# A change to a kernel

A Trainium2 kernel in raw Bass. Each change is traced through the code before it is run; then its result is given, and at the end why.

## The inputs

From the reference program:

~~~python
kernel_name = 'mk_perceiver_d2_seqx_r4_3bd6bf'
~~~

The reference program's inputs, by name, type and shape:

~~~text
x: float32 [1, 128, 256]
ctx_1024: float32 [1, 12544, 256]
mask_BxS2_bk0: bool [1, 12544]
L0_xattn_Wq: float32 [256, 1024]
L0_xattn_Wkv: float32 [256, 2048]
L0_xattn_Wo: float32 [1024, 256]
L0_xattn_bo: float32 [256]
L0_attn_alpha: float32 []
L0_attn_Wq: float32 [256, 256]
L0_attn_bq: float32 [256]
L0_attn_Wk: float32 [256, 256]
L0_attn_bk: float32 [256]
L0_attn_Wv: float32 [256, 256]
L0_attn_bv: float32 [256]
L0_attn_W_o: float32 [16, 16, 16]
L0_attn_Wfc: float32 [256, 256]
L0_attn_bfc: float32 [256]
L0_ffn_Wg: float32 [256, 8]
L0_ffn_bg: float32 [8]
L0_ffn_W1: float32 [8, 256, 512]
L0_ffn_b1: float32 [8, 512]
L0_ffn_W2: float32 [8, 512, 256]
L0_ffn_b2: float32 [8, 256]
L1_xattn_W: float32 [256, 256]
L1_xattn_b: float32 [256]
L1_attn_W_xproj: float32 [256, 96]
L1_attn_W_dt: float32 [64, 256]
L1_attn_b_dt: float32 [256]
L1_attn_A_log: float32 [256, 16]
L1_attn_D: float32 [256]
L1_ffn_gate_w: float32 [32, 256]
L1_ffn_gate_bias: float32 [32]
L1_ffn_expert_gate: float32 [32, 128, 256]
L1_ffn_expert_up: float32 [32, 128, 256]
L1_ffn_expert_down: float32 [32, 256, 128]
L1_ffn_shared_gate: float32 [256, 256]
L1_ffn_shared_up: float32 [256, 256]
L1_ffn_shared_down: float32 [256, 256]
~~~

## The kernel

This version passes the check below. Parts that the changes do not touch are left out, as marked.

~~~python
from contextlib import ExitStack
import concourse.bass as bass
from concourse import mybir
F32 = mybir.dt.float32
F32R = mybir.dt.float32r
BF16 = mybir.dt.bfloat16
I32 = mybir.dt.int32
U8 = mybir.dt.uint8
ALU = mybir.AluOpType
ACT = mybir.ActivationFunctionType
AX_X = mybir.AxisListType.X
P = 128
D = 256
KT = D // P
EPS = 1e-5
BIG = 1e30
NT = 7
CK = NT * P
HK = CK // 2
H0, DH0 = 16, 64
H1, DH1 = 16, 16
HPT = P // DH1
E0, F0 = 8, 512
E1, F1 = 32, 128
NS1 = 2
EA = E1 + NS1
GR, TG, TE = 4, 2, 8
NST, DTR = 16, 64
def build(nc, t, out):
    with ExitStack() as top:
        def sb(name, shape, dt=F32, ctx=top):
            return ctx.enter_context(nc.sbuf_tensor(name, shape, dt))
        ps = top.enter_context(nc.psum_tensor("ps", [P, 8, 512], F32))
        named = {}
        def sem(name):
            if name not in named:
                named[name] = top.enter_context(nc.semaphore(name))
            return named[name]
        count = {}
        def link(eng, ins, name):
            count[name] = count.get(name, 0) + 1
            ins.then_inc(sem(name), 1)
            eng.wait_ge(sem(name), count[name])
        v = {}
        def keep(name, shape, dt=F32):
            v[name] = sb(name, shape, dt)
            return v[name]
        res = keep("res", [P, D])
        xn = keep("xn", [P, D])
        xnT = keep("xnT", [P, KT, P])
        st6 = keep("st6", [P, 6])
        mv = keep("mv", [P, 2])
        vare = keep("vare", [P, 1])
        minus_half = keep("minus_half", [P, 1])
        rstd = keep("rstd", [P, 1])
        ident = keep("ident", [P, P])
        keep("ones", [P, P])
        keep("row0", [P, P])
        keep("tri", [P, P])
        keep("hmask", [P, HPT])
        keep("below", [P, E1, E1])
        keep("disti", [P, 2, P], I32)
        keep("dist", [P, P])
        keep("brow", [1, 3 * D])
        for name in ("aq", "ak", "av", "afc"):
            keep(name, [P, KT, D])
        keep("awo", [P, KT, DH1])
# ... lines 68 to 84 stand in the diff
            link(dve, nc.vector.bn_stats(st6[:, :], res[:, :]), "norm_chain")
            link(dve, nc.vector.bn_aggr(mv[:, :], st6[:, :]), "norm_chain")
            nc.vector.tensor_scalar(vare[:, :], mv[:, 1:2], EPS, None, ALU.add).then_inc(sem("var_ready"), 1)
            dve.wait_ge(sem("rstd_ready"), n + 1)
            nc.vector.tensor_scalar(xn[:, :], res[:, :], mv[:, 0:1], rstd[:, 0:1], ALU.subtract,
                                    ALU.mult).then_inc(sem("xn_ready"), 1)
            dve.wait_ge(sem("xn_turned"), n + 1)
            nc.vector.tensor_copy(xnT[:, :, :], ps[:, 7, 0:D].rearrange("p (k q) -> p k q", k=KT)).then_inc(
                sem("xnT_ready"), 1)
        def norm_pool(pool, n):
            pool.wait_ge(sem("var_ready"), n + 1)
            nc.gpsimd.tensor_tensor(rstd[:, :], vare[:, :], minus_half[:, :], ALU.pow).then_inc(sem("rstd_ready"), 1)
        def norm_tensor(pe, n):
            pe.wait_ge(sem("xn_ready"), n + 1)
            for k in range(KT):
                mm = nc.tensor.transpose(ps[:, 7, k * P:(k + 1) * P], xn[:, k * P:(k + 1) * P], ident[:, :])
            mm.then_inc(sem("xn_turned"), 1)
# ... lines 102 to 107 stand in the diff
                v["d_raw0"] = sb("d_raw0", [P, KT, CK], F32, second)
                for name, width in (("d_cTh", CK), ("d_cTl", CK), ("d_wxh", D), ("d_wxl", D)):
                    v[name] = sb(name, [P, KT, width], F32R, second)
                with ExitStack() as first:
                    v["w1"] = sb("w1", [P, KT, E0, F0], F32, first)
                    v["w2"] = sb("w2", [P, E0 * F0 // P, D], F32, first)
                    v["b1"] = sb("b1", [P, E0 * F0 // P], F32, first)
                    stage_band(nc, t, sb, sem, link, ps, norms, v)
                    stage_mix0(nc, t, sb, sem, link, ps, norms, v)
                stage_relu_context(nc, t, sb, sem, link, ps, norms, v)
            v["wu"] = sb("wu", [P, KT, EA * F1], F32, experts)
            v["wd"] = sb("wd", [P, EA, D], F32, experts)
            stage_scan(nc, t, sb, sem, link, ps, norms, v)
            stage_mix1(nc, t, sb, sem, link, ps, norms, v)
            finish(nc, sem, res, out, 6)
def finish(nc, sem, res, out, stages):
    with nc.Block() as block:
        @block.sync
        def _(sp):
            sp.wait_ge(sem("res_ready"), stages)
            sp.dma_start(out[:, :], res[:, :]).then_inc(sem("out_stored"), 16)
            sp.wait_ge(sem("out_stored"), 16)
def by_pair(x):
    return x[:, :, :].rearrange("p (m s) q -> p m s q", s=2)
def q_ps(ps):
    return ps[:, 0:2, :].rearrange("p b (m q) -> p (b m) q", q=P)
def stage_context(nc, t, sb, sem, link, ps, norms, v):
    norm_vector, norm_pool, norm_tensor = norms
    res, xnT, ident, ones = v["res"], v["xnT"], v["ident"], v["ones"]
    chunks = t["ctxT"].shape[0]
    steps = H0 * chunks
    AHEAD = 5
    RING = 2
    HG = 8
    SCALE = DH0 ** -0.5
    W = H0 * DH0
    WG = HG * DH0
    PAIRS = H0 // 2
    v_steps = [u for u in range(steps - HG) if u % HG < NT]
    VS = len(v_steps)
    with ExitStack() as keep:
        U = sb("U", [P, H0, P], F32, keep)
        den = sb("den", [P, H0], F32, keep)
        rden = sb("rden", [P, H0], F32, keep)
        qh = sb("qh", [P, H0, P], F32R, keep)
        ql = sb("ql", [P, H0, P], F32R, keep)
        K = sb("K", [P, 2 * RING, CK], F32R, keep)
        cTh = [sb(f"cTh{i}", [P, KT, CK], F32R, keep) for i in range(2)]
        cTl = [sb(f"cTl{i}", [P, KT, CK], F32R, keep) for i in range(2)]
# ... lines 157 to 163 stand in the diff
        al = sb("al", [P, 4], F32, keep)
        rs = sb("rs", [P, 4], F32, keep)
        wkh = sb("wkh", [P, KT, W], F32R, keep)
        wkl = sb("wkl", [P, KT, W], F32R, keep)
        wvh = sb("wvh", [P, KT, W], F32R, keep)
        wvl = sb("wvl", [P, KT, W], F32R, keep)
        with ExitStack() as at_end:
            wo = sb("wo", [P, PAIRS, D], F32, at_end)
            oT = sb("oT", [P, PAIRS, P], F32, at_end)
        V0 = sb("V0", [P, NT, HG, P], F32R, keep)
        with ExitStack() as at_start:
            wq = sb("wq", [P, KT, W], F32, at_start)
            wk = sb("wk", [P, KT, W], F32, at_start)
            wv = sb("wv", [P, KT, W], F32, at_start)
        V = [V0, sb("V1", [P, NT, HG, P], F32R, keep)]
        S = [ps[:, 2 * i:2 * i + 2, 0:HK] for i in range(2)]
        turned = ps[:, 4:6, :].rearrange("p b n -> p (b n)")
        pT_ps = turned[:, 0:CK].rearrange("p (t q) -> p t q", q=P)
        O_ps = turned[:, CK:CK + P]
        OT_ps = ps[:, 6, 0:2 * P]
        halves = (slice(0, DH0), slice(DH0, P))
        left, right = slice(0, WG), slice(WG, W)
        def piece_bank(p):
            return 4 + p % 4 if p < AHEAD else 7
        def first_bank(i):
            return (5, 6, 7, 6, 7, 6, 7)[i]
        def key_slot(h):
            return 2 * ((h // 2) % RING) + h % 2
        def piece_of(p, s):
            return key_slot(2 * (p // 2) + s), slice((p % 2) * HK, (p % 2 + 1) * HK)
        def v_high(g, i):
            return V[g % 2][:, i, :, 0:DH0]
        def v_low(g, i):
            return V[g % 2][:, i, :, DH0:P]
        def by_head(x):
            return x.rearrange("p (h c) -> p h c", c=DH0)
        with nc.Block() as block:
            @block.sync
            def _(sp):
# ... lines 203 to 220 left out
                sp.wait_ge(sem("pv_done"), steps - HG)
# ... lines 222 to 224 left out
            def _(pool):
                def split_context(c):
                    b = c % 2
                    pool.wait_ge(sem("rawT_in"), 16 * (c + 1))
                    if c >= 2:
                        pool.wait_ge(sem("piece_done"), H0 * (c - 1))
# ... lines 231 to 239 left out
                def split_values(j):
                    g, i = j // NT + 1, j % NT
                    pool.wait_ge(sem("vraw_ready"), j + 1)
# ... lines 243 to 245 left out
                    else:
                        pool.wait_ge(sem("pv_done"), HG * (g - 1))
                    link(pool, nc.gpsimd.tensor_copy(v_high(g, i), by_head(Vraw[:, j % 2, :])), "pool_chain")
                    nc.gpsimd.tensor_tensor(v_low(g, i), by_head(Vraw[:, j % 2, :]), v_high(g, i).bitcast(F32),
                                            ALU.subtract).then_inc(sem("v_split"), 1)
# ... lines 251 to 273 left out
                nc.gpsimd.affine_select(out=v["below"][:, :, :], in_=v["below"][:, :, :], compare_op=ALU.is_gt,
                                        fill=0.0, base=0, pattern=[[1, E1], [-1, E1]], channel_multiplier=0)
# ... lines 276 to 278 left out
                for u in range(steps - HG):
                    if u % HG < NT:
                        split_values(v_steps.index(u))
                    if u % H0 == H0 - 1 and u // H0 + 2 < chunks:
                        split_context(u // H0 + 2)
            @block.scalar
            def _(act):
                act.wait_ge(sem("q_done"), 1)
                for s in range(2):
                    for d in range(2):
                        nc.scalar.activation(by_pair(qh)[halves[d], :, s, :], q_ps(ps)[halves[s]], ACT.Copy,
                                             scale=SCALE).then_inc(sem("qh_ready"), 1)
                def high_parts(p):
                    act.wait_ge(sem("piece_done"), p + 1)
                    if p // 2 >= RING:
                        act.wait_ge(sem("scores_done"), 2 * (p // 2 - RING) + 2)
                    for s in range(2):
                        slot, cols = piece_of(p, s)
                        nc.scalar.copy(K[halves[s], slot, cols], ps[halves[s], piece_bank(p), 0:HK]).then_inc(
                            sem("kh_ready"), 1)
                def exp_step(u):
                    par, h, b = (u // H0) % 2, u % H0, u % 4
                    act.wait_ge(sem("max_done"), u + 1)
                    if u >= 4:
                        act.wait_ge(sem("u_added"), u - 3)
                    nc.scalar.activation(al[:, b:b + 1], nm[:, 1 - par, h:h + 1], ACT.Exp,
                                         bias=nm[:, par, h:h + 1], scale=-1.0)
                    nc.scalar.activation(prob[:, :, :], S[u % 2], ACT.Exp, bias=nm[:, par, h:h + 1],
                                         scale=1.0, accum_out=rs[:, b:b + 1]).then_inc(sem("exp_done"), 1)
                for p in range(AHEAD):
                    high_parts(p)
                    if p == 2:
                        for s in range(2):
                            act.wait_ge(sem("ql_ready"), s + 1)
                            nc.scalar.copy(by_pair(ql)[halves[1 - s], :, s, :],
                                           by_pair(ql)[halves[s], :, s, :].bitcast(F32)).then_inc(sem("ql_doubled"), 1)
                for i in range(NT):
                    act.wait_ge(sem("v_done"), i + 1)
                    nc.scalar.copy(v_high(0, i), by_head(ps[:, first_bank(i), :])).then_inc(sem("first_vh"), 1)
# ... lines 318 to 333 stand in the diff
                        act.wait_ge(sem("heads_turned"), 1)
                        nc.scalar.copy(oT[:, 0:4, :].rearrange("p m q -> p (m q)"), ps[:, 7, :]).then_inc(sem("oT_ready"), 1)
                act.wait_ge(sem("heads_turned"), 2)
                nc.scalar.copy(oT[:, 4:7, :].rearrange("p m q -> p (m q)"), ps[:, 7, 0:3 * P]).then_inc(sem("oT_ready"), 1)
                act.wait_ge(sem("heads_turned"), 3)
                nc.scalar.copy(oT[:, 7, :], ps[:, 4, 0:P]).then_inc(sem("oT_ready"), 1)
            @block.vector
            def _(dve):
                nc.vector.memset(U[:, :, :].rearrange("p h c -> p (h c)"), 0.0)
                nc.vector.memset(den[:, :], 0.0)
                link(dve, nc.vector.memset(nm[:, :, :].rearrange("p a h -> p (a h)"), BIG), "post_chain")
                dve.wait_ge(sem("x_in"), 16)
                norm_vector(dve, 0)
                def split_key_weight(part, n):
                    dve.wait_ge(sem("wk_in"), 16 * n)
                    nc.vector.tensor_copy(wkh[:, :, part], wk[:, :, part]).then_inc(sem("wk_split"), 1)
                    dve.wait_ge(sem("wk_split"), 2 * n - 1)
                    nc.vector.tensor_tensor(wkl[:, :, part], wk[:, :, part], wkh[:, :, part].bitcast(F32),
                                            ALU.subtract).then_inc(sem("wk_split"), 1)
                def low_parts(p):
                    dve.wait_ge(sem("kh_ready"), 2 * p + 2)
                    for s in range(2):
                        slot, cols = piece_of(p, s)
                        ins = nc.vector.tensor_tensor(K[halves[1 - s], slot, cols], ps[halves[s], piece_bank(p), 0:HK],
                                                      K[halves[s], slot, cols].bitcast(F32), ALU.subtract)
                    ins.then_inc(sem("kl_ready"), 1)
                def max_step(u):
                    par, h = (u // H0) % 2, u % H0
                    dve.wait_ge(sem("max_done"), u)
                    dve.wait_ge(sem("scores_done"), u + 1)
                    nc.vector.tensor_reduce(nmx[:, :], S[u % 2], mybir.AxisListType.XY, ALU.max,
                                            negate=True).then_inc(sem("chunk_max"), 1)
                    dve.wait_ge(sem("chunk_max"), u + 1)
                    nc.vector.tensor_scalar(nm[:, par, h:h + 1], nmx[:, :], nm[:, 1 - par, h:h + 1], None,
                                            ALU.min).then_inc(sem("max_done"), 1)
                def add_parts(u):
                    dve.wait_ge(sem("pv_done"), u + 1)
                    nc.vector.tensor_reduce(osb[:, :], OT_ps.rearrange("p (a q) -> p q a", a=2), AX_X,
# ... lines 372 to 378 stand in the diff
                    h = 2 * m
                    dve.wait_ge(sem("u_added"), steps - H0 + h + 2)
                    nc.vector.reciprocal(rden[:, h:h + 2], den[:, h:h + 2])
                    link(dve, nc.vector.tensor_tensor(U[:, h:h + 2, 0:DH0], U[:, h:h + 2, 0:DH0], U[:, h:h + 2, DH0:P],
                                                      ALU.add), "post_chain")
                    nc.vector.tensor_tensor(U[:, h, :].rearrange("p (s c) -> p s c", s=2), U[:, h:h + 2, 0:DH0],
                                            rden[:, h:h + 2].unsqueeze(2).broadcast_to([P, 2, DH0]),
                                            ALU.mult).then_inc(sem("U_scaled"), 1)
                split_key_weight(left, 1)
                for s in range(2):
                    dve.wait_ge(sem("qh_ready"), 2 * s + 2)
                    nc.vector.scalar_tensor_tensor(
                        by_pair(ql)[halves[s], :, s, :], q_ps(ps)[halves[s]], SCALE,
                        by_pair(qh)[halves[s], :, s, :].bitcast(F32), ALU.mult, ALU.subtract).then_inc(sem("ql_ready"), 1)
                split_key_weight(right, 2)
                for p in range(AHEAD):
                    low_parts(p)
                for i in range(NT):
                    dve.wait_ge(sem("first_vh"), i + 1)
                    nc.vector.tensor_tensor(v_low(0, i), by_head(ps[:, first_bank(i), :]), v_high(0, i).bitcast(F32),
                                            ALU.subtract).then_inc(sem("first_vl"), 1)
                    if i == 1:
                        max_step(0)
# ... lines 402 to 425 stand in the diff
                dve.wait_ge(sem("y0_done"), 1)
                nc.vector.tensor_tensor(res[:, :], res[:, :], ps[:, 0, 0:D], ALU.add).then_inc(sem("res_ready"), 1)
            @block.tensor
            def _(pe):
                pe.wait_ge(sem("ident_ready"), 1)
                norm_tensor(pe, 0)
                pe.wait_ge(sem("wq_in"), 16)
                for m in range(PAIRS):
                    for k in range(KT):
                        mm = nc.tensor.matmul(ps[:, m // 4, (m % 4) * P:(m % 4 + 1) * P], wq[:, k, m * P:(m + 1) * P],
                                              xnT[:, k, :], start=(k == 0), stop=(k == KT - 1))
                mm.then_inc(sem("q_done"), 1)
                def piece(p):
                    c, m, half, n = p // H0, (p % H0) // 2, p % 2, 0
                    for w, x in ((wkh, cTh[c % 2]), (wkl, cTh[c % 2]), (wkh, cTl[c % 2])):
                        if p == 0 and n == KT:
                            pe.wait_ge(sem("wk_split"), 2)
                        if p % H0 == 0 and n == 2 * KT:
                            pe.wait_ge(sem("cT_split"), 2 * c + 2)
                        for k in range(KT):
                            mm = nc.tensor.matmul(ps[:, piece_bank(p), 0:HK], w[:, k, m * P:(m + 1) * P],
                                                  x[:, k, half * HK:(half + 1) * HK],
                                                  start=(n == 0), stop=(n == 3 * KT - 1))
                            n += 1
                    mm.then_inc(sem("piece_done"), 1)
                def values(g, i, bank):
                    c, n = g // 2, 0
                    cols = (left, right)[g % 2]
                    for x, w in ((cTh[c % 2], wvh), (cTl[c % 2], wvh), (cTh[c % 2], wvl)):
                        for k in range(KT):
                            mm = nc.tensor.matmul(ps[:, bank, :], x[:, k, i * P:(i + 1) * P], w[:, k, cols],
                                                  start=(n == 0), stop=(n == 3 * KT - 1))
                            n += 1
                    mm.then_inc(sem("v_done"), 1)
                def scores(u):
                    h, b = u % H0, u % 2
                    for half in range(2):
                        keys = K[:, key_slot(u), half * HK:(half + 1) * HK]
                        nc.tensor.matmul(S[b][:, half, :], qh[:, h, :], keys, start=True, stop=False)
                        mm = nc.tensor.matmul(S[b][:, half, :], ql[:, h, :], keys, start=False, stop=True)
                    mm.then_inc(sem("scores_done"), 1)
# ... lines 467 to 472 stand in the diff
                        mm = nc.tensor.transpose(ps[:, bank, i * P:(i + 1) * P], U[:, 2 * m, :], ident[:, :])
                    mm.then_inc(sem("heads_turned"), 1)
                def project(pairs):
                    for m in pairs:
                        mm = nc.tensor.matmul(ps[:, 0, 0:D], oT[:, m, :], wo[:, m, :], start=False,
                                              stop=(m == PAIRS - 1))
                    return mm
                pe.wait_ge(sem("cT_split"), 1)
                pe.wait_ge(sem("wk_split"), 1)
                piece(0)
                piece(1)
                piece(2)
                piece(3)
                pe.wait_ge(sem("kl_ready"), 1)
                piece(4)
                pe.wait_ge(sem("wv_split"), 1)
                for i in range(NT):
                    if i == 2:
                        pe.wait_ge(sem("ql_doubled"), 2)
                        pe.wait_ge(sem("kl_ready"), 2)
                        scores(0)
                        scores(1)
                    if i < 3:
                        pe.wait_ge(sem("kl_ready"), i + 2)
                    else:
                        pe.wait_ge(sem("first_vl"), i - 1)
                    values(0, i, first_bank(i))
                pe.wait_ge(sem("kl_ready"), AHEAD)
                pe.wait_ge(sem("first_vl"), 1)
                pe.wait_ge(sem("wk_split"), 4)
                pe.wait_ge(sem("wv_split"), 2)
# ... lines 504 to 522 stand in the diff
                        if j == 0:
# ... lines 524 to 562 stand in the diff
                turn_heads((7,), 4)
                pe.wait_ge(sem("oT_ready"), 3)
                project((7,)).then_inc(sem("y0_done"), 1)
def stage_mix1(nc, t, sb, sem, link, ps, norms, v):
    norm_vector, norm_pool, norm_tensor = norms
    res, xnT = v["res"], v["xnT"]
    wg, wu, wd, below = v["wg"], v["wu"], v["wd"], v["below"]
    FACTOR = 2.5
    EB = 4
    blocks = [range(e, min(e + EB, EA)) for e in range(0, EA, EB)]
    with ExitStack() as own:
        sc = sb("f_sc", [P, E1], F32, own)
        ch = sb("f_ch", [P, E1], F32, own)
        best = sb("f_best", [P, GR, 8], F32, own)
        gs = sb("f_gs", [P, GR], F32, own)
        gsel = sb("f_gsel", [P, GR], F32, own)
        grank = sb("f_grank", [P, GR], F32, own)
        gw = sb("f_gw", [P, GR, GR], F32, own)
        gt = sb("f_gt", [P, GR, GR], F32, own)
        top = sb("f_top", [P, TE], F32, own)
        over = sb("f_over", [P, E1], F32, own)
        same = sb("f_same", [P, E1], F32, own)
        PAD = E1 // 2
        run = [sb(f"f_run{i}", [P, PAD + E1], F32, own) for i in range(2)]
        sel = sb("f_sel", [P, E1], F32, own)
        one = sb("f_one", [P, 2], F32, own)
        comb = sb("f_comb", [P, EA], F32, own)
        gate = [sb(f"f_gate{i}", [P, EB * F1], F32, own) for i in range(2)]
# ... lines 591 to 594 left out
        with nc.Block() as block:
            @block.vector
            def _(dve):
# ... lines 598 to 610 left out
                link(dve, nc.vector.tensor_tensor(ch[:, :], sc[:, :], v["br1"][:, :], ALU.add), "mix1_chain")
# ... lines 612 to 617 left out
                link(dve, nc.vector.tensor_tensor(ch[:, :].rearrange("p (g e) -> p g e", g=GR),
                                                  ch[:, :].rearrange("p (g e) -> p g e", g=GR),
                                                  gsel[:, :].unsqueeze(2).broadcast_to([P, GR, E1 // GR]), ALU.mult), "mix1_chain")
# ... lines 621 to 627 left out
                while shift < E1:
                    link(dve, nc.vector.tensor_tensor(run[1 - a][:, PAD:], run[a][:, PAD:],
                                                      run[a][:, PAD - shift:PAD + E1 - shift], ALU.add), "mix1_chain")
# ... lines 631 to 640 left out
                nc.vector.memset(comb[:, E1:EA], 1.0)
                nc.vector.tensor_scalar(comb[:, 0:E1], sel[:, :], one[:, 1:2], FACTOR, ALU.mult,
# ... lines 643 to 666 left out
            def _(act):
                act.wait_ge(sem("logits1_done"), 1)
                nc.scalar.activation(sc[:, :], ps[:, 6, 0:E1], ACT.Exp, scale=-1.0).then_inc(sem("logits1_exp"), 1)
# ... lines 670 to 678 left out
            def _(pe):
                norm_tensor(pe, 5)
                for k in range(KT):
                    mm = nc.tensor.matmul(ps[:, 6, 0:E1], xnT[:, k, :], v["wr1"][:, k, :], start=(k == 0), stop=(k == KT - 1))
# ... lines 683 to 708 left out
def stage_scan(nc, t, sb, sem, link, ps, norms, v):
# ... lines 710 to 714 left out
    W = BD * NST
    with ExitStack() as own:
        ea = sb("e_ea", [P, D * NST], F32, own)
        dtT = sb("e_dtT", [DTR, P], F32, own)
        bc = sb("e_bc", [P, 2 * NST], F32, own)
# ... lines 720 to 732 left out
        def cn(x):
            return x.rearrange("p (c n) -> p c n", n=NST)
        def over_states(x):
            return x.unsqueeze(2).broadcast_to([P, BD, NST])
        def over_channels(x):
            return x.unsqueeze(1).broadcast_to([P, BD, NST])
        def bank2(n):
            return ps[:, n:n + 2, :].rearrange("p b n -> p (b n)")
        with nc.Block() as block:
# ... lines 742 to 747 left out
            def _(pool):
                norm_pool(pool, 4)
                def inputs(n):
# ... lines 751 to 753 left out
                    nc.gpsimd.tensor_tensor(cn(g[b][:, :]), over_states(dx[:, cols]), over_channels(bc[:, 0:NST]),
# ... lines 755 to 763 left out
                for n in range(NB):
                    b = n % 2
                    pool.wait_ge(sem("R_ready"), n + 1)
                    nc.gpsimd.tensor_tensor(cn(R[b][:, :]), cn(R[b][:, :]), over_channels(bc[:, NST:2 * NST]),
# ... lines 768 to 784 left out
            def _(dve):
                norm_vector(dve, 4)
                dve.wait_ge(sem("dt_done"), 1)
                nc.vector.tensor_copy(dtT[:, :], ps[0:DTR, 4, 0:P]).then_inc(sem("dtT_ready"), 1)
                nc.vector.tensor_copy(bc[:, :], ps[:, 5, 0:2 * NST]).then_inc(sem("bc_ready"), 1)
# ... lines 790 to 794 left out
                steps = 0
                def halved(op):
                    nonlocal steps
                    for cols in (slice(0, D // 2), slice(D // 2, D)):
                        if steps >= 2:
                            dve.wait_ge(sem("softplus_steps"), steps - 1)
                        op(cols).then_inc(sem("softplus_steps"), 1)
                        steps += 1
# ... lines 803 to 811 left out
                dve.wait_ge(sem("softplus_steps"), steps)
# ... lines 813 to 842 left out
                link(dve, nc.vector.tensor_tensor(y[:, :], xn[:, :], v["dskip"][:, :], ALU.mult), "scan_chain")
# ... lines 844 to 855 left out
            def _(pe):
                norm_tensor(pe, 4)
                pe.wait_ge(sem("late_in"), 96)
                for k in range(KT):
                    mm = nc.tensor.matmul(ps[0:DTR, 4, 0:P], v["wxp"][:, k, 0:DTR], xnT[:, k, :], start=(k == 0), stop=(k == KT - 1))
                for k in range(KT):
                    mm = nc.tensor.matmul(ps[:, 5, 0:2 * NST], xnT[:, k, :], v["wxp"][:, k, DTR:DTR + 2 * NST],
                                          start=(k == 0), stop=(k == KT - 1))
                mm.then_inc(sem("dt_done"), 1)
                nc.tensor.matmul(ps[:, 6, 0:D], ones[0:1, :], v["bdt"][:, :], start=True, stop=False)
                pe.wait_ge(sem("dtT_ready"), 1)
                nc.tensor.matmul(ps[:, 6, 0:D], dtT[:, :], v["wdt"][:, :], start=False, stop=True).then_inc(sem("z_done"), 1)
# ... lines 868 to 892 left out
def stage_relu_context(nc, t, sb, sem, link, ps, norms, v):
    norm_vector, norm_pool, norm_tensor = norms
    res, xnT, ident, wx, bx = v["res"], v["xnT"], v["ident"], v["wx"], v["bx"]
    chunks = t["ctxT"].shape[0]
    last = chunks // 2 - 1
    with ExitStack() as own:
# ... lines 899 to 909 left out
        kNh = [sb(f"d_kNh{i}", [P, NT, D], F32R, own) for i in range(2)]
        kNl = [sb(f"d_kNl{i}", [P, NT, D], F32R, own) for i in range(2)]
# ... lines 912 to 921 left out
        S = ps[:, 2:4, 0:HK]
        O = ps[:, 6, 0:D]
        KG = 2 * KT
        NG = (NT + 1) // 2
        KB = [7, 4, 5, 7]
        PG = [range(0, 4), range(4, NT)]
        def part(x, g):
            return x[:, g // 2, (g % 2) * HK:(g % 2 + 1) * HK]
        def tiles_of(n):
            return slice(2 * n, min(2 * n + 2, NT))
        with nc.Block() as block:
# ... lines 933 to 971 left out
            def _(act):
                def keys(g):
                    nc.scalar.activation(part(kT, g), ps[:, g % 2, 0:HK], ACT.Relu, bias=bx[:, g // 2:g // 2 + 1],
# ... lines 975 to 982 left out
                for m in range(KT):
                    nc.scalar.activation(qT[:, m, :], ps[:, 6, m * P:(m + 1) * P], ACT.Relu, bias=bx[:, m:m + 1],
# ... lines 985 to 988 left out
                def exp_step(b):
                    nc.scalar.activation(al[:, b:b + 1], nm[:, 1 - b:2 - b], ACT.Exp, bias=nm[:, b:b + 1], scale=-1.0)
                    nc.scalar.activation(prob[:, :, :], S, ACT.Exp, bias=nm[:, b:b + 1], scale=1.0,
                                         accum_out=rs[:, b:b + 1]).then_inc(sem("dexp_done"), 1)
# ... lines 993 to 1001 left out
                exp_step(0)
                def round_of(i, end):
                    for b in range(2):
# ... lines 1005 to 1017 left out
                        if more:
# ... lines 1019 to 1023 left out
                            exp_step(1 - b)
# ... lines 1025 to 1102 left out
            def _(pe):
# ... lines 1104 to 1112 left out
                def turn_keys(n):
                    for a, tile in enumerate(range(NT)[tiles_of(n)]):
# ... lines 1115 to 1118 left out
                def scores(b, low_parts):
# ... lines 1120 to 1122 left out
                    for n, (q, c) in enumerate(((qh, kTh), (ql, kTh), (qh, kTl))):
                        if n == 2:
                            pe.wait_ge(sem("dkTl_ready"), low_parts)
# ... lines 1126 to 1132 left out
                for g in range(KG):
                    if g == 2:
                        norm_tensor(pe, 3)
                        pe.wait_ge(sem("wx_in"), 32)
                        for m in range(KT):
                            for k in range(KT):
                                mm = nc.tensor.matmul(ps[:, 6, m * P:(m + 1) * P], wx[:, k, m * P:(m + 1) * P],
# ... lines 1140 to 1154 left out
                def round_of(i, end):
                    for b in range(2):
# ... lines 1157 to 1188 left out
                        for p, c in ((pTh, kNh[b]), (pTh, kNl[b]), (pTl, kNh[b])):
                            for k in range(NT):
                                mm = nc.tensor.matmul(O, p[:, k * P:(k + 1) * P], c[:, k, :],
                                                      start=(n == 0), stop=(n == 3 * NT - 1))
# ... lines 1193 to 1206 left out
def stage_mix0(nc, t, sb, sem, link, ps, norms, v):
# ... lines 1208 to 1211 left out
    with ExitStack() as own:
        hT = [sb(f"c_hT{i}", [P, FT, P], F32, own) for i in range(2)]
        acc = [res[:, :], sb("c_acc", [P, D], F32, own)[:, :]]
        lg = sb("c_lg", [P, E0], F32, own)
        ex = sb("c_ex", [P, E0], F32, own)
        sel = sb("c_sel", [P, E0], F32, own)
        rank = sb("c_rank", [P, E0], F32, own)
        comb = sb("c_comb", [P, E0], F32, own)
        one = sb("c_one", [P, 4], F32, own)
        wins = sb("c_wins", [P, E0, E0], F32, own)
        ties = sb("c_ties", [P, E0, E0], F32, own)
        combT = sb("c_combT", [E0, P], F32, own)
        with nc.Block() as block:
            @block.gpsimd
            def _(pool):
                norm_pool(pool, 2)
                pool.wait_ge(sem("wx_in"), 32)
                nc.gpsimd.tensor_copy(v["d_wxh"][:, :, :], v["wx"][:, :, :]).then_inc(sem("wxh_ready"), 1)
                pool.wait_ge(sem("wxh_ready"), 1)
                nc.gpsimd.tensor_tensor(v["d_wxl"][:, :, :], v["wx"][:, :, :], v["d_wxh"][:, :, :].bitcast(F32),
# ... lines 1232 to 1238 left out
            def _(dve):
# ... lines 1240 to 1242 left out
                link(dve, nc.vector.tensor_tensor(lg[:, :], ps[:, 6, 0:E0], v["bg"][:, :], ALU.add), "mix0_chain")
# ... lines 1244 to 1247 left out
                rank_select(nc, dve, link, "mix0_chain", ex[:, :], E0, 2, wins[:, :, :], ties[:, :, :], rank[:, :],
# ... lines 1249 to 1267 left out
                nc.vector.tensor_copy(combT[:, :], ps[0:E0, 6, P:2 * P]).then_inc(sem("combT_ready"), 1)
                for e in range(2, E0):
                    if e == E0 - 1:
# ... lines 1271 to 1274 left out
                dve.wait_ge(sem("y2_added"), E0)
                nc.vector.tensor_tensor(res[:, :], res[:, :], acc[1], ALU.add).then_inc(sem("res_ready"), 1)
            @block.scalar
            def _(act):
# ... lines 1279 to 1291 left out
                for e in range(1, E0):
                    rectified(e)
            @block.tensor
            def _(pe):
                norm_tensor(pe, 2)
                pe.wait_ge(sem("router0_in"), 48)
                for k in range(KT):
                    mm = nc.tensor.matmul(ps[:, 6, 0:E0], xnT[:, k, :], v["wg0"][:, k, :], start=(k == 0), stop=(k == KT - 1))
# ... lines 1300 to 1320 left out
                for e in range(E0):
                    if e + 2 < E0:
                        hidden(e + 2)
                    down(e)
                    if e == 3:
                        nc.tensor.transpose(ps[0:E0, 6, P:2 * P], comb[:, :], ident[:, :]).then_inc(sem("comb0_turned"), 1)
                    if e == 5:
                        pe.wait_ge(sem("combT_ready"), 1)
                        nc.tensor.matmul(ps[:, 7, 0:D], combT[:, :], v["b2"][:, :], start=True, stop=True).then_inc(sem("y2_done"), 1)
def stage_band(nc, t, sb, sem, link, ps, norms, v):
# ... lines 1331 to 1334 left out
    with ExitStack() as own:
# ... lines 1336 to 1358 left out
        with nc.Block() as block:
            @block.sync
            def _(sp):
                sp.dma_start(v["wg0"][:, :, :], t["wg0"]).then_inc(sem("router0_in"), 16)
                sp.dma_start(v["bg"][:, :], t["bg"].partition_broadcast(P)).then_inc(sem("router0_in"), 16)
                sp.dma_start(v["b2"][:, :], t["b2"]).then_inc(sem("router0_in"), 16)
# ... lines 1365 to 1367 left out
                sp.dma_start(v["wx"][:, :, :], t["wx"]).then_inc(sem("wx_in"), 16)
                sp.dma_start(v["bx"][:, :], t["bx"]).then_inc(sem("wx_in"), 16)
                sp.dma_start(v["d_raw0"][:, :, :], t["ctxT"][0]).then_inc(sem("dctx_in0"), 16)
                sp.dma_start(v["wxp"][:, :, :], t["wxp"]).then_inc(sem("late_in"), 16)
                sp.dma_start(v["wdt"][:, :], t["wdt"]).then_inc(sem("late_in"), 16)
                sp.dma_start(v["bdt"][:, :], t["bdt"]).then_inc(sem("late_in"), 16)
                sp.dma_start(v["dskip"][:, :], t["dskip"].partition_broadcast(P)).then_inc(sem("late_in"), 16)
                sp.dma_start(v["wr1"][:, :, :], t["wr1"]).then_inc(sem("late_in"), 16)
                sp.dma_start(v["br1"][:, :], t["br1"].partition_broadcast(P)).then_inc(sem("late_in"), 16)
# ... lines 1377 to 1512 left out
def layout(inputs):
# ... lines 1514 to 1519 left out
    def side_by_side(routed, shared):
        return rows(np.concatenate([a[routed].reshape(E1 * F1, D), a[shared]], 0).T)
    ctx = a["ctx_1024"][0]
    n = ctx.shape[0] // CK
    t = {
# ... lines 1525 to 1527 left out
        "wk0": rows(a["L0_xattn_Wkv"][:, :H0 * DH0]),
        "wv0": rows(a["L0_xattn_Wkv"][:, H0 * DH0:]),
# ... lines 1530 to 1535 left out
        "wg0": rows(a["L0_ffn_Wg"]), "bg": a["L0_ffn_bg"], "b2": a["L0_ffn_b2"],
        "w1": a["L0_ffn_W1"].reshape(E0, KT, P, F0).transpose(2, 1, 0, 3), "b1": cols(a["L0_ffn_b1"]),
        "w2": rows(a["L0_ffn_W2"].reshape(E0 * F0, D)),
        "wx": rows(a["L1_xattn_W"].T), "bx": cols(a["L1_xattn_b"]),
        "mask": a["mask_BxS2_bk0"].reshape(n, CK),
        "wxp": rows(a["L1_attn_W_xproj"]), "wdt": a["L1_attn_W_dt"], "bdt": a["L1_attn_b_dt"][None, :],
        "dskip": a["L1_attn_D"], "alog": a["L1_attn_A_log"].reshape(-1),
        "wr1": rows(a["L1_ffn_gate_w"].T), "br1": a["L1_ffn_gate_bias"],
# ... lines 1544 to 1563 left out
~~~

## The check

Each version is built for the chip and then run in the instruction-level simulator with its race detector on. The run must end, and the outputs must be finite and agree with the reference within bounds. A version can fail by a data race, a semaphore race, a deadlock, NaN or inf, wrong values, a read of memory that it has not written, or a refusal by the build. The simulator fills memory that was never written with NaN and refuses most reads of bytes that still belong to an earlier tile.

## Change 1, to the kernel above

~~~diff
--- before.py
+++ after.py
@@ -68,17 +68,6 @@
         keep("abqk", [P, 2 * KT])
         keep("alpha", [P, 1])
         keep("zero", [P, 1])
-        keep("wg0", [P, KT, E0])
-        keep("bg", [P, E0])
-        keep("b2", [E0, D])
-        keep("wx", [P, KT, D])
-        keep("bx", [P, KT])
-        keep("wxp", [P, KT, DTR + 2 * NST])
-        keep("wdt", [DTR, D])
-        keep("bdt", [1, D])
-        keep("dskip", [P, D])
-        keep("wr1", [P, KT, E1])
-        keep("br1", [P, E1])
         def norm_vector(dve, n):
             if n > 0:
                 dve.wait_ge(sem("res_ready"), n)
@@ -102,6 +91,17 @@
             pe.wait_ge(sem("xnT_ready"), n + 1)
         norms = (norm_vector, norm_pool, norm_tensor)
         stage_context(nc, t, sb, sem, link, ps, norms, v)
+        keep("wg0", [P, KT, E0])
+        keep("bg", [P, E0])
+        keep("b2", [E0, D])
+        keep("wx", [P, KT, D])
+        keep("bx", [P, KT])
+        keep("wxp", [P, KT, DTR + 2 * NST])
+        keep("wdt", [DTR, D])
+        keep("bdt", [1, D])
+        keep("dskip", [P, D])
+        keep("wr1", [P, KT, E1])
+        keep("br1", [P, E1])
         with ExitStack() as experts:
             v["wg"] = sb("wg", [P, KT, EA * F1], F32, experts)
             with ExitStack() as second:
@@ -157,7 +157,7 @@
         raw = sb("raw", [P, KT, CK], F32, keep)
         Vraw = sb("Vraw", [P, 2, WG], F32, keep)
         prob = sb("prob", [P, 2, HK], F32, keep)
-        pT = sb("pT", [P, NT, 2, P], F32R, keep)
+        pT = [sb(f"pT{i}", [P, NT, 2, P], F32R, keep) for i in range(2)]
         osb = sb("osb", [P, P], F32, keep)
         nm = sb("nm", [P, 2, H0], F32, keep)
         nmx = sb("nmx", [P, 1], F32, keep)
@@ -318,16 +318,16 @@
                     if i == 2:
                         exp_step(0)
                 for u in range(steps):
-                    act.wait_ge(sem("p_turned"), u + 1)
-                    nc.scalar.activation(pT[:, :, 0, :], pT_ps, ACT.Copy).then_inc(sem("pTh_ready"), 1)
-                    if u + 1 < steps:
-                        exp_step(u + 1)
-                    if u in v_steps:
-                        j = v_steps.index(u)
+                    if u - 1 in v_steps:
+                        j = v_steps.index(u - 1)
                         act.wait_ge(sem("v_done"), NT + j + 1)
                         if j >= 2:
                             act.wait_ge(sem("v_split"), j - 1)
                         nc.scalar.copy(Vraw[:, j % 2, :], ps[:, 6, :]).then_inc(sem("vraw_ready"), 1)
+                    act.wait_ge(sem("p_turned"), u + 1)
+                    nc.scalar.activation(pT[u % 2][:, :, 0, :], pT_ps, ACT.Copy).then_inc(sem("pTh_ready"), 1)
+                    if u + 1 < steps:
+                        exp_step(u + 1)
                     if u + AHEAD < steps:
                         high_parts(u + AHEAD)
                     if u == steps - 2:
@@ -372,7 +372,7 @@
                                             ALU.add).then_inc(sem("o_added"), 1)
                 def update_sums(u):
                     h, b = u % H0, u % 4
-                    dve.wait_ge(sem("p_turned"), u + 2)
+                    dve.wait_ge(sem("p_turned"), u + 3)
                     nc.vector.scalar_tensor_tensor(U[:, h, :], U[:, h, :], al[:, b:b + 1], O_ps,
                                                    ALU.mult, ALU.add).then_inc(sem("u_added"), 1)
                 def scale_sums(m):
@@ -402,24 +402,24 @@
                         max_step(1)
                 for u in range(steps):
                     h, b = u % H0, u % 4
+                    if 1 <= u and u - 1 + AHEAD < steps:
+                        low_parts(u - 1 + AHEAD)
                     if u >= 1:
                         add_parts(u - 1)
-                        if u - 1 + AHEAD < steps:
-                            low_parts(u - 1 + AHEAD)
                     dve.wait_ge(sem("pTh_ready"), u + 1)
-                    nc.vector.tensor_tensor(pT[:, :, 1, :], pT_ps, pT[:, :, 0, :].bitcast(F32),
+                    nc.vector.tensor_tensor(pT[u % 2][:, :, 1, :], pT_ps, pT[u % 2][:, :, 0, :].bitcast(F32),
                                             ALU.subtract).then_inc(sem("pTl_ready"), 1)
-                    if u >= 1:
-                        update_sums(u - 1)
+                    if u >= 2:
+                        update_sums(u - 2)
+                    if u + 2 < steps:
+                        max_step(u + 2)
                     if u >= H0:
                         dve.wait_ge(sem("u_added"), u - H0 + 1)
                     nc.vector.tensor_scalar(den[:, h:h + 1], den[:, h:h + 1], al[:, b:b + 1],
                                             rs[:, b:b + 1], ALU.mult, ALU.add)
-                    if u + 2 < steps:
-                        max_step(u + 2)
-                    m = (u - (steps - H0)) // 2 - 1
-                    if u > steps - H0 and u % 2 == 0:
-                        scale_sums(m)
+                    if u >= steps - H0 + 3 and u % 2 == 1:
+                        scale_sums((u - (steps - H0) - 3) // 2)
+                update_sums(steps - 2)
                 add_parts(steps - 1)
                 update_sums(steps - 1)
                 scale_sums(PAIRS - 1)
@@ -467,6 +467,21 @@
                 def turn_sums(u):
                     pe.wait_ge(sem("o_added"), u + 1)
                     return nc.tensor.transpose(O_ps, osb[:, :], ident[:, :])
+                def weighted_sum(u):
+                    h, g = u % H0, u // HG
+                    pe.wait_ge(sem("pTl_ready"), u + 1)
+                    if u in v_steps:
+                        pe.wait_ge(sem("vraw_ready"), v_steps.index(u) + 1)
+                    if h % HG == 0:
+                        if g == 0:
+                            pe.wait_ge(sem("first_vl"), NT)
+                        else:
+                            pe.wait_ge(sem("v_split"), NT * g)
+                    for k in range(NT):
+                        mm = nc.tensor.matmul(OT_ps, V[g % 2][:, k, h % HG, :],
+                                              pT[u % 2][:, k, :, :].rearrange("p a q -> p (a q)"),
+                                              start=(k == 0), stop=(k == NT - 1))
+                    mm.then_inc(sem("pv_done"), 1)
                 def turn_heads(pairs, bank):
                     pe.wait_ge(sem("U_scaled"), pairs[-1] + 1)
                     for i, m in enumerate(pairs):
@@ -504,19 +519,29 @@
                 for u in range(steps):
                     h, g = u % H0, u // HG
                     pe.wait_ge(sem("exp_done"), u + 1)
-                    if u >= 2:
-                        pe.wait_ge(sem("u_added"), u - 1)
+                    if u >= 1:
+                        pe.wait_ge(sem("pTl_ready"), u)
+                    if u >= 3:
+                        pe.wait_ge(sem("u_added"), u - 2)
                     for k in range(NT):
                         mm = nc.tensor.transpose(pT_ps[:, k, :],
                                                  prob[:, :, :].rearrange("p a n -> p (a n)")[:, k * P:(k + 1) * P],
                                                  ident[:, :])
+                    if u >= 2:
+                        mm = turn_sums(u - 2)
+                    mm.then_inc(sem("p_turned"), 1)
                     if u >= 1:
-                        mm = turn_sums(u - 1)
-                    mm.then_inc(sem("p_turned"), 1)
+                        weighted_sum(u - 1)
                     if u + 2 < steps:
                         if u % 2 == 0:
                             pe.wait_ge(sem("kl_ready"), u + 4)
                         scores(u + 2)
+                    p = u + AHEAD
+                    if p < steps:
+                        if p == AHEAD:
+                            pe.wait_ge(sem("first_vl"), NT)
+                        pe.wait_ge(sem("kl_ready"), p)
+                        piece(p)
                     if u in v_steps:
                         j = v_steps.index(u)
                         gn, i = g + 1, u % HG
@@ -524,39 +549,25 @@
                             pe.wait_ge(sem("first_vl"), NT)
                         else:
                             pe.wait_ge(sem("vraw_ready"), j)
+                        if u >= 1:
+                            pe.wait_ge(sem("o_added"), u)
                         if gn % 2 == 0 and i == 0:
                             pe.wait_ge(sem("cT_split"), gn + 2)
                         values(gn, i, 6)
-                    p = u + AHEAD
-                    if p < steps:
-                        if p == AHEAD:
-                            pe.wait_ge(sem("first_vl"), NT)
-                        pe.wait_ge(sem("kl_ready"), p)
-                        piece(p)
                     if u == steps - 1:
                         pe.wait_ge(sem("consts_ready"), 1)
                         pe.wait_ge(sem("post_in"), 32)
                         nc.tensor.matmul(ps[:, 0, 0:D], ones[0:1, :], v["brow"][0:1, 0:D], start=True, stop=False)
                         pe.wait_ge(sem("oT_ready"), 1)
                         project(range(0, 4))
-                    pe.wait_ge(sem("pTl_ready"), u + 1)
-                    if u in v_steps:
-                        pe.wait_ge(sem("vraw_ready"), v_steps.index(u) + 1)
-                    if h % HG == 0:
-                        if g == 0:
-                            pe.wait_ge(sem("first_vl"), NT)
-                        else:
-                            pe.wait_ge(sem("v_split"), NT * g)
-                    for k in range(NT):
-                        mm = nc.tensor.matmul(OT_ps, V[g % 2][:, k, h % HG, :],
-                                              pT[:, k, :, :].rearrange("p a q -> p (a q)"),
-                                              start=(k == 0), stop=(k == NT - 1))
-                    mm.then_inc(sem("pv_done"), 1)
                     if u == steps - 3:
                         pe.wait_ge(sem("kl_ready"), steps)
                         turn_heads((0, 1, 2, 3), 7)
-                    if u == steps - 1:
-                        turn_heads((4, 5, 6), 7)
+                pe.wait_ge(sem("u_added"), steps - 2)
+                turn_sums(steps - 2).then_inc(sem("p_turned"), 1)
+                weighted_sum(steps - 1)
+                turn_heads((4, 5, 6), 7)
+                pe.wait_ge(sem("u_added"), steps - 1)
                 turn_sums(steps - 1).then_inc(sem("p_turned"), 1)
                 pe.wait_ge(sem("oT_ready"), 2)
                 project(range(4, 7))
~~~

### Trace

1. The diff, hunk by hunk.
   - Eleven `keep` calls (`wg0` to `br1`) move from before to after `stage_context`.
   - `pT` becomes a list of two.
   - Scalar: the `Vraw` copy moves to the start of the next trip, and the high copy goes to `pT[u % 2]`.
   - `update_sums` waits for `p_turned` at `u + 3`.
   - Vector loop: `low_parts` comes first, `update_sums` lags by two, `max_step` precedes the `den` update, and `scale_sums` has a new schedule.
   - Tensor: `weighted_sum(u)` on bank 6 becomes a function run one trip late. `turn_sums` on bank 5 lags by two. `piece` on bank 7 precedes `values` on bank 6. New waits are on `pTl_ready`, `o_added` and `u_added`, and there is an epilogue.

2. Do the moved tensors have a writer before any read? `stage_band` issues `sp.dma_start(v["wg0"]...)` and one DMA for each of the other ten names, after the allocation. `wx` is read in `stage_mix0` behind `wx_in` 32, `wxp` behind `late_in` 96, and `wg0` behind `router0_in` 48. The printed lines of `stage_context` use none of the eleven. Its tensors are released after its Block, and the band's own tensors reuse that space too.

3. Space in `stage_context`, per partition. The second `pT` adds 7·2·128·4 = 7168 bytes. Removed are 64+32+1024+2048+8+768+1024+1024+1024+256+128 = 7400 bytes. The sum falls by 232. In later stages the same tensors are live as before.

4. Is `pT` reused too early? The scalar write of `pT[u % 2]` waits for `p_turned` u+1. That comes from PE trip u, while the last reader of the slot, `weighted_sum(u-2)`, is issued in PE trip u-1. The Trainium skill's TensorE page says matmuls start and complete in program order, so that reader is finished. At u=2, slot 0 was read by `weighted_sum(0)` in trip 1, before `p_turned` 3. The single `prob` is rewritten by `exp_step(u+1)` only after `p_turned` u+1.

5. Banks 4 and 5. PE trip u overwrites `pT_ps` after `pTl_ready` u, so the subtraction of step u-1 is done, and with it the scalar copy it waited for. `O_ps` shares bank 5 and was last read by `update_sums(u-3)`; the wait `u_added` u-2 is exactly its count. Trip 3 waits for 1, trip 10 for 8. Could the vector read of `O_ps` meet a scalar read of bank 5? `update_sums(u-2)` follows the subtraction, which waited for `pTh_ready` u+1; the next scalar copy needs `p_turned` u+2, behind `u_added` u-1. No meeting is possible.

6. Does `update_sums(k)` read the right sum? `turn_sums(k)` runs in trip k+2, whose increment is number k+3, the new wait value. At k=0 that is 3. At k=steps-2 it is steps+1, given by the first epilogue `turn_sums`; k=steps-1 waits for steps+2, given by the second.

7. `osb` is single. `add_parts(u-1)` overwrites what `turn_sums(u-2)` reads. It waits for `pv_done` u, set by `weighted_sum(u-1)`, which PE issues after `turn_sums(u-2)` in the same trip. In-order completion closes this, also in the epilogue.

8. Bank 6 has two users.
   - `weighted_sum(u-1)` overwrites `OT_ps` of step u-2; `turn_sums(u-2)` just before waited for `o_added` u-1.
   - It also overwrites `values` of trip u-1; it waits for `vraw_ready` at `v_steps.index(u-1) + 1`.
   - `values` in trip u waits for `o_added` u, so `add_parts(u-1)` has read.
   - At u=0 there is no `OT_ps` data, and `first_vl` NT covers the initial use.
   - A step outside `v_steps`, such as u=7, leaves no undrained values: trip 7's `weighted_sum(6)` waited for the copy.

9. Can the engines lock up? Middle trip u.
   - PE needs `exp_done` u+1 from scalar trip u-1, `pTl_ready` u, `u_added` u-2 and `o_added` u-1 from vector trip u-1.
   - `weighted_sum(u-1)` needs the scalar copy at the head of scalar trip u, which needs only values from PE trip u-1 and an old `v_split`.
   - `scores(u+2)` for even u needs `kl_ready` u+4, from vector trip u-1.
   - `piece(u+5)` needs `kl_ready` u+5, from `low_parts(u+4)` at the head of vector trip u, before that trip waits for `pv_done` u. Its `kh_ready` comes from scalar trip u-1.
   - `values` needs `o_added` u from the vector trip u, which needs `pv_done` u, already issued.
   - `max_step(u+2)` needs `scores_done` u+3 from PE trip u; scalar `exp_step(u+1)` needs `max_done` u+2 from vector trip u-1.
   No cycle. Trip 1 holds as well: `values(1, 0, 6)` in trip 0 precedes the scalar copy.

10. The V slots. For j=7 (g=2) the pool waits for `pv_done` 8, which `weighted_sum(7)` gives in PE trip 8, before `values` of that trip. Scalar's copy of j=9 is in trip 11 and needs `v_split` 8, so it is supplied. `weighted_sum(8)` in trip 9 waits for `v_split` 7. The pool lines 231 to 239 and 243 to 245 are not printed, so nothing is concluded from them.

11. `al` and `rs` have four slots. `exp_step(u)` waits for `u_added` u-3, which is `update_sums(u-4)`, in vector trip u-2. The `den` update of u-4 is earlier on that strict FIFO. The `den` reuse waits for `u_added` u-15, whose update is in vector trip u-14, after `den` of u-16.

12. `scale_sums`: u=steps-13 gives m=0, u=steps-1 gives m=6, then m=7 follows. m=6 waits for `u_added` steps-2, satisfied by `update_sums(steps-3)` in that trip. All eight pairs are covered.

13. The epilogue. `turn_sums(steps-2)` waits for `u_added` steps-2; that update follows the last subtraction, so bank 5 is quiet. `weighted_sum(steps-1)` follows `o_added` steps-1 and waits for `pTl_ready` steps. `turn_heads((4,5,6), 7)` needs `U_scaled` 7, available from vector trip steps-1, and bank 7 was copied out before `oT_ready` 1. The last `turn_sums` waits for `u_added` steps-1, which needs only `p_turned` steps+1. Bank 0 is free after `exp_done` steps. `wo` and `oT` lie over V0, last used by step steps-9, whose count is `pv_done` steps-8.

14. `high_parts(u+5)` for odd u needs `scores_done` u+3, issued in PE trip u before the piece; for even u it needs u+2. K slots are not overwritten early.

15. The forecast is a pass. The riskiest new access is the late write of `OT_ps` in bank 6 between `values` and the vector reader; `vraw_ready`, the `o_added` wait in `turn_sums`, and `pe.wait_ge(sem("o_added"), u)` order it. Remaining doubt lies in the unprinted pool and sync lines.

Verdict before the run: it passes the check (chance of passing: 90 in 100).

### Result

The version passed the check. It also gave the right result on a Trainium2 chip.

## Why change 1 passed

A near version failed with a data race:

~~~text
PsumBankConflict: PSUM bank conflict (core 0): Activation READ(ps) and the earlier DVE READ(ps) both use PSUM bank 5, partitions 0-31, and nothing orders them: the earlier instruction is DVE instruction #49 and engine Activation is only synchronized with DVE instructions through #43.
[cut]
~~~

From that version to this one:

~~~diff
--- before.py
+++ after.py
@@ -405,6 +405,4 @@
                     if 1 <= u and u - 1 + AHEAD < steps:
                         low_parts(u - 1 + AHEAD)
-                    if u >= 2:
-                        update_sums(u - 2)
                     if u >= 1:
                         add_parts(u - 1)
@@ -412,4 +410,6 @@
                     nc.vector.tensor_tensor(pT[u % 2][:, :, 1, :], pT_ps, pT[u % 2][:, :, 0, :].bitcast(F32),
                                             ALU.subtract).then_inc(sem("pTl_ready"), 1)
+                    if u >= 2:
+                        update_sums(u - 2)
                     if u + 2 < steps:
                         max_step(u + 2)
~~~

The easiest place to break is bank 5. `turned` spans banks 4 and 5, so the last three tiles of `pT_ps` share bank 5 with `O_ps`. Scalar reads it in the high copy into `pT[u % 2][:, :, 0, :]`, and the vector engine reads it in `update_sums`.

`update_sums(u - 2)` waits for `p_turned` u+1, the same count that releases the scalar copy of trip u, so that wait cannot separate the two reads. Its position does. It now follows the subtraction, which stands behind `dve.wait_ge(sem("pTh_ready"), u + 1)`, so the scalar copy is complete. The next scalar copy needs `p_turned` u+2, which PE gives only after waiting for `u_added` u-1, the increment of this very update.

The near version called `update_sums(u - 2)` before that wait. Its message reports an Activation READ and an earlier DVE READ of `ps` in bank 5 with nothing ordering them. It does not print the two lines; the pair is likely the scalar copy and `update_sums`.

The rule is in the message and in the Trainium skill's PSUM page: reads by two engines in one bank and quadrant conflict, even at disjoint columns. The near version on a chip is not run.

The trace in hindsight. The forecast was right. Step 5 decided it: it asked whether the vector read of `O_ps` could meet a scalar read of bank 5, and closed both sides with `pTh_ready` u+1 and `u_added` u-1. Step 15 nevertheless ranked bank 6 as the riskiest access, while the near version broke in bank 5.



Step 10 applies the `pv_done` 8 wait to j=7 although the condition above that `else` is left out, so that part rests on an unseen line. The passes in the simulator and on the chip leave no fault shown in the unprinted pool and sync lines, the doubt of step 15.

To carry over. When a vector read of PSUM is moved within a loop, check whether its wait is the same count that releases another engine's read of that bank; if so, look for a completion wait before it and for a wait on its own increment before the other engine's next read.
